# A change to a kernel

A Trainium2 kernel in raw Bass. Each change is traced through the code before it is run; then its result is given, and at the end why.

## The inputs

From the reference program:

~~~python
kernel_name = 'mk_gnn_preln_d4_gnn_r32_8c9f20'
~~~

The reference program's inputs, by name, type and shape:

~~~text
x: float32 [3125, 128]
src: int32 [100000]
dst: int32 [100000]
edge_type_4: int32 [100000]
L0_gnn_W_l1: float32 [128, 256]
L0_gnn_b_l1: float32 [256]
L0_gnn_W_r1: float32 [128, 256]
L0_gnn_W_l2: float32 [256, 128]
L0_gnn_b_l2: float32 [128]
L0_gnn_W_r2: float32 [256, 128]
L1_gnn_W_et: float32 [4, 128, 128]
L1_gnn_b_et: float32 [4, 128]
L1_gnn_W_ih: float32 [384, 128]
L1_gnn_b_ih: float32 [384]
L1_gnn_W_hh: float32 [384, 128]
L1_gnn_b_hh: float32 [384]
L1_gnn_i_w: float32 [128, 256]
L1_gnn_i_b: float32 [128]
L1_gnn_j_w: float32 [128, 128]
L1_gnn_j_b: float32 [128]
L2_gnn_W1: float32 [128, 128]
L2_gnn_b1: float32 [128]
L2_gnn_W2: float32 [128, 128]
L2_gnn_b2: float32 [128]
L3_gnn_W: float32 [128, 128]
L3_gnn_b: float32 [128]
~~~

## The kernel

This version passes the check below. Parts that the changes do not touch are left out, as marked.

~~~python
from contextlib import ExitStack
import concourse.bass as bass
from concourse import mybir
ALU = mybir.AluOpType
ACT = mybir.ActivationFunctionType
AX = mybir.AxisListType
F32, F16, BF16 = mybir.dt.float32, mybir.dt.float16, mybir.dt.bfloat16
I32, U8, F8 = mybir.dt.int32, mybir.dt.uint8, mybir.dt.float8e4
P = 128
N = 3125
D = 128
E = 100000
KT = 4
NB = (N + P - 1) // P
NLAST = N - (NB - 1) * P
CH = 448
NCH = (N + CH - 1) // CH
NT = NCH * CH
NP = NB * P
ER, EC = 125, 800
WD = 2
NW = NT // WD
WP = 112
WG = NW // WP
CAP = 128
CELL = (KT + 1) * NB * WD
TCELL = KT * NB * WD
GD = 32
GW = GD // WD
NG = NT // GD
GC = CH // GD
PIECE = NB * CH
EPS = 1e-5
OH = 4
OHW = 384
RING = 4
UNTYPED = KT
NQ = NB // 4 + 1
AGG = {"l0a": 0, "l0b": 1, "l2a": 2, "l2b": 3, "l3a": 4}
BLK = {"l0p": 0, "l0o": 1, "l2p": 2, "l2o": 3, "l3o": 4}
TR = {"l0h": 0, "l1h": 1, "l1t0": 2, "l1t1": 3, "l2h": 4}
DEG = {"deg0": 0, "deg2": 1, "deg3": 2}
LN = {"l0": 0, "l1": 1, "l2": 2, "l3": 3}
MULT_MAX = 16
class Chain:
    def __init__(self, eng, sem):
        self.eng, self.sem, self.n, self.i, self.m = eng, sem, 0, None, 0
    def __call__(self, ins):
        self.n += 1
        ins.then_inc(self.sem, 1)
        at = self.n if self.i is None else self.i * self.m + self.n
        self.eng.wait_ge(self.sem, at)
    def enter(self, i, m):
        self.i, self.m, self.start = i, m, self.n
    def leave(self, trips):
        assert self.n - self.start == self.m, (self.n - self.start, self.m)
        self.n, self.i = self.start + trips * self.m, None
def build(nc, a, out, packed, adj):
    ctx = ExitStack()
    with ctx:
        def sb(name, shape, dt):
            return ctx.enter_context(nc.sbuf_tensor(name, shape, dt))
        sems = {}
        def S(name):
            if name not in sems:
                sems[name] = ctx.enter_context(nc.semaphore(name))
            return sems[name]
        ctx.enter_context(nc.allow_non_contiguous_dma(reason="small bias columns and row heads"))
        ident = sb("ident", [P, P], F32)
        ones = sb("ones", [P, P], F32)
# ... lines 71 to 73 left out
        iota16 = sb("iota16", [P, CELL], F16)
# ... lines 75 to 80 left out
        T = sb("T", [P, 4 * NP], F32)
        T0, T1, T2, T3 = (T[:, i * NP:(i + 1) * NP] for i in range(4))
        ring = sb("ring", [P, RING, PIECE], U8)
        ring8 = ring[:, :, :].bitcast(F8).rearrange("p s (g h d) -> p s h g d", g=GC, h=NB)
        tmp = sb("tmp", [P, 11, CH], F32)
        keys = tmp[:, :, :].rearrange("p a b -> p (a b)")[:, 0:3 * NW].rearrange("p (q w) -> p q w", q=3)
        cntT = sb("cntT", [KT, NP], F32)
# ... lines 88 to 96 left out
        fl = sb("fl", [P, 8], F32)
        flag_i = sb("flag_i", [1, 1], I32)
# ... lines 99 to 101 left out
        pad_i = sb("pad_i", [1, CAP], I32)
# ... lines 103 to 108 left out
        WT = sb("WT", [D, 14, D], F32)
# ... lines 110 to 116 left out
        e_dst, e_src, e_typ = (T[0:ER, i * EC:(i + 1) * EC].bitcast(I32) for i in range(3))
# ... lines 118 to 120 left out
        WA = WG * CAP
        wa = [T[0:WP, i * WA:(i + 1) * WA] for i in range(7)]
        oh = ring[:, 0, 0:OH * OHW * 2].bitcast(F16).rearrange("p (s c) -> p s c", s=OH)
        stage = ring[:, 1:3, 0:(KT + 1) * NB * GD]
        stage8 = stage.bitcast(F8).rearrange("p s (c d) -> p s c d", d=GD)
        ps = ctx.enter_context(nc.psum_tensor("ps", [P, 8, 512], F32))
        adj_w = adj.rearrange("k c p (g b) -> p k c g b", g=GC)
        NSTEP = 3
        block = ctx.enter_context(nc.Block())
        @block.sync
        def _(sp):
            def gate(sem, value):
                sp.wait_ge(sem, value)
                sp.sem_inc(S("sp_passed"), 1)
            for t, name in ((e_dst, "dst"), (e_src, "src"), (e_typ, "edge_type_4")):
                sp.dma_start(t, a[name].rearrange("(r c) -> r c", c=EC)).then_inc(S("edges_in"), 16)
            sp.dma_start(rf_i[:, :], a["dst"].rearrange("(o r c) -> o r c", o=1, c=EC)[:, :, 0]).then_inc(S("heads_in"), 16)
            sp.wait_ge(S("pack_ready"), 2)
            sp.dma_start(packed[0:E].rearrange("(r c) -> r c", c=EC), e_dst).then_inc(S("packed_out"), 16)
            sp.dma_start(packed[E:E + CAP].rearrange("(o c) -> o c", o=1), pad_i[:, :]).then_inc(S("packed_out"), 16)
            sp.sem_inc(S("stage_free0"), 1)
            sp.sem_inc(S("stage_free1"), 1)
            with sp.Fori(0, NCH) as c:
                with sp.Fori(0, GC // 2) as j:
                    it = c * (GC // 2) + j
                    for s in range(2):
                        gate(S(f"stage_ready{s}"), it * (GW // 2) + GW // 2)
                        dst = adj_w[:, :, bass.ds(c, 1), bass.ds(j * 2 + s, 1), :]
                        sp.dma_start(dst, stage[:, s, :].rearrange("p (k c g b) -> p k c g b", k=KT + 1, c=1, g=1)
                                     ).then_inc(S(f"stage_out{s}"), 16)
                    for s in range(2):
                        sp.wait_ge(S(f"stage_out{s}"), it * 16 + 16)
                        sp.sem_inc(S(f"stage_free{s}"), 1)
            def untyped(name):
                def load(c, s, n):
                    gate(S(f"ag_mm{s}"), n)
                    sp.dma_start(ring[:, s:s + 1, :], adj[UNTYPED, c].rearrange("c p b -> p c b")).then_inc(S(f"ag_piece{s}"), 16)
                n0, n1 = AGG[name] * (NCH // 2 + 1), AGG[name] * (NCH // 2)
                with sp.Fori(0, NCH // 2) as i:
                    load(bass.ds(i * 2, 1), 0, i + n0 + 1)
                    load(bass.ds(i * 2 + 1, 1), 1, i + n1 + 1)
                load(slice(NCH - 1, NCH), 0, n0 + NCH // 2 + 1)
            def typed(step):
                with sp.Fori(0, NCH) as c:
                    for k in range(KT):
                        gate(S(f"ty_mm{k}"), c + step * NCH + 1)
                        sp.dma_start(ring[:, k:k + 1, :], adj[k, bass.ds(c, 1)].rearrange("c p b -> p c b")).then_inc(S(f"ty_piece{k}"), 16)
            for s in range(2):
                sp.sem_inc(S(f"ag_mm{s}"), 1)
            for k in range(KT):
                sp.sem_inc(S(f"ty_mm{k}"), 1)
            untyped("l0a")
            untyped("l0b")
            sp.wait_ge(S("ag_mm0"), 1 + 2 * (NCH // 2 + 1))
            sp.wait_ge(S("ag_mm1"), 1 + 2 * (NCH // 2))
            for step in range(NSTEP):
                typed(step)
            for k in range(2):
                sp.wait_ge(S(f"ty_mm{k}"), 1 + NSTEP * NCH)
            untyped("l2a")
            untyped("l2b")
            untyped("l3a")
            sp.wait_ge(S("l3_out"), NQ)
            sp.dma_start(out[0:(NB - 1) * P, :].rearrange("(b p) d -> p b d", p=P), x_nm[:, 0:NB - 1, :]).then_inc(S("stored"), 16)
            sp.dma_start(out[(NB - 1) * P:N, :], x_nm[0:NLAST, NB - 1, :]).then_inc(S("stored"), 16)
            sp.wait_ge(S("stored"), 32)
        @block.gpsimd
        def _(pool):
            g = nc.gpsimd
            g.iota(iota_i[:, :], [[1, CELL]], base=0, channel_multiplier=0).then_inc(S("consts"), 1)
            g.iota(wbase_i[:, :], [[WD * WP, WG]], base=0, channel_multiplier=WD).then_inc(S("consts"), 1)
            g.memset(ident[:, :], 0.0).then_inc(S("ident_zero"), 1)
            pool.wait_ge(S("ident_zero"), 1)
            g.affine_select(out=ident[:, :], in_=ident[:, :], compare_op=ALU.not_equal, fill=1.0, base=0,
                            pattern=[[-1, P]], channel_multiplier=1).then_inc(S("ident"), 1)
            pool.wait_ge(S("rowidx"), 1)
            for w in range(WG):
                if w >= 4:
                    pool.wait_ge(S("row_used"), w - 3)
                pool.indirect_dma_start(out=rows_i[w % 4], out_offset=None, in_=a["dst"].rearrange("(r c) -> r c", c=EC),
                                        in_offset=bass.IndirectOffsetOnAxis(ap=small_i[0:WP, 0, w:w + 1], axis=0)
                                        ).then_inc(S(f"row_in{w % 4}"), 16)
            pool.wait_ge(S("startidx"), 1)
            pool.wait_ge(S("packed_out"), 32)
            for w in range(WG):
                pool.indirect_dma_start(out=wa[0][:, w * CAP:(w + 1) * CAP].bitcast(I32), out_offset=None,
                                        in_=packed.rearrange("(e o) -> e o", o=1),
                                        in_offset=bass.IndirectOffsetOnAxis(ap=small_i[0:WP, 1, w:w + 1], axis=0)
                                        ).then_inc(S("windows_in"), 16)
        @block.tensor
        def _(pe):
            mm = nc.tensor.matmul
            pe.wait_ge(S("heads"), 1)
            pe.wait_ge(S("ones"), 1)
            mm(ps[:, 0, 0:ER], ones[0:1, :], rf[:, :], start=True, stop=True).then_inc(S("heads_mm"), 1)
            pe.wait_ge(S("ident"), 1)
            pe.wait_ge(S("raw_in"), 16 * 6)
            for q in range(4):
# ... lines 219 to 246 left out
            with pe.Fori(0, NG // 2) as i:
                for s in range(2):
                    for w in range(GW):
# ... lines 250 to 252 left out
                        if half == 0:
                            pe.wait_ge(S(f"pair_free{bank}"), i * (GW // 4) + n // 8 + 1)
                        if w == 0:
                            pe.wait_ge(S(f"rowsum_free{s}"), i + 1)
                        mm(ps[:, bank, half * CELL:(half + 1) * CELL], oh[:, slot, 0:P], oh[:, slot, P:P + CELL],
                           start=True, stop=True)
                        t = mm(ps[:, 4 + s, w:w + 1], oh[:, slot, 0:P], ones16[:, 0:1], start=True, stop=True)
                        t.then_inc(S("oh_free"), 1)
            def degree_row(name):
                n0 = DEG[name] * NCH
                for c in range(NCH):
                    if n0 + c >= 2:
                        pe.wait_ge(S("deg_used"), n0 + c - 1)
                    mm(ps[:, 6 + c % 2, 0:CH], ones[0:KT, :], cntT[:, c * CH:(c + 1) * CH], start=True, stop=True
                       ).then_inc(S("deg_mm"), 1)
            pe.wait_ge(S("pairs_done"), 1)
            degree_row("deg0")
            for b in range(NB):
                t = mm(ps[:, 5, b:b + 1], cntT[:, b * P:(b + 1) * P], ones[0:KT, 0:1], start=True, stop=True)
            t.then_inc(S("degn"), 1)
            pe.wait_ge(S("fl_a"), 1)
            mm(ps[0:1, 4, 0:1], fl[0:WP, 0:1], ones[0:WP, 0:1], start=True, stop=True)
            nc.tensor.transpose(ps[0:1, 4, 128:256], fl[:, 1:2], ident[:, :]).then_inc(S("fl_b"), 1)
            def transposes(name, src, wait):
                wait()
                n0 = TR[name] * NQ
                for q in range(NQ):
                    if n0 + q >= 2:
                        pe.wait_ge(S("tr_copied"), n0 + q - 1)
                    for b in range(4 * q, min(4 * q + 4, NB)):
                        t = nc.tensor.transpose(ps[:, 6 + q % 2, (b % 4) * P:(b % 4 + 1) * P], src(b), ident[:, :])
                    t.then_inc(S("tr_mm"), 1)
            def accumulate(bank, slot, parts, src):
                for b in range(NB):
                    for r in range(parts):
                        t = mm(ps[:, bank, 0:CH].rearrange("p (g d) -> p g d", d=GD), src(b, r), ring8[:, slot, b],
                               start=(b == 0 and r == 0), stop=(b == NB - 1 and r == parts - 1))
                return t
            def gate(sem, value):
                pe.wait_ge(sem, value)
                pe.sem_inc(S("pe_passed"), 1)
            def untyped(name, parts, src, wait):
                wait()
                turns = (AGG[name] * (NCH // 2 + 1), AGG[name] * (NCH // 2))
                def chunk(s, i):
                    gate(S(f"ag_piece{s}"), (i + turns[s] + 1) * 16)
                    gate(S(f"ag_bank{s}"), i + turns[s] + 1)
                    accumulate(s, s, parts, src).then_inc(S(f"ag_mm{s}"), 1)
                with pe.Fori(0, NCH // 2) as i:
                    for s in range(2):
                        chunk(s, i)
                chunk(0, NCH // 2)
            def blocks(name, ready, terms, bank0=2):
                n0 = BLK[name] * NQ
                for q in range(NQ):
                    ready(q)
                    if n0 + q >= 2:
                        pe.wait_ge(S("blk_used"), n0 + q - 1)
                    for b in range(4 * q, min(4 * q + 4, NB)):
                        ts = terms(b)
                        for j, (l, r) in enumerate(ts):
                            t = mm(ps[:, bank0 + q % 2, (b % 4) * P:(b % 4 + 1) * P], l, r,
                                   start=(j == 0), stop=(j == len(ts) - 1))
                    t.then_inc(S("blk_mm"), 1)
            def once(*waits):
                def f(q=0):
                    if q == 0:
                        for s, v in waits:
                            pe.wait_ge(S(s), v)
                return f
            def blk(Tb):
                return lambda b: Tb[:, b * P:(b + 1) * P]
            f16 = lambda b, r: op[:, b, r, :]
            b16 = lambda b, r: opb[:, b, r, :]
            transposes("l0h", lambda b: hn[:, b, :], once(("ln_ln", 1), ("flag", 1), ("deg_used", NCH)))
            untyped("l0a", 2, f16, once(("ln_op", 1)))
            pe.wait_ge(S("ag_post"), NCH)
            pe.wait_ge(S("tr_copied"), NQ)
            with pe.Fori(0, NCH) as c:
                for m in range(2):
# ... lines 333 to 341 left out
            degree_row("deg2")
            pe.wait_ge(S("deg_used"), 2 * NCH)
            transposes("l1h", lambda b: hn[:, b, :], once(("ln_ln", 2)))
            for step in range(NSTEP):
                pe.wait_ge(S("ln_op"), 2)
                pe.wait_ge(S("tr_copied"), (step + 2) * NQ)
                with pe.Fori(0, NCH) as i:
                    c = i + step * NCH
                    for k in range(KT):
                        gate(S(f"ty_piece{k}"), c * 16 + 16)
                        gate(S(f"ty_bank{k % 2}"), c * 2 + k // 2 + 1)
                        accumulate(k % 2, k, 2, f16).then_inc(S(f"ty_mm{k}"), 1)
                    mm(ps[:, 2, 0:CH], bet[:, :], cntT[:, bass.ds(i * CH, CH)], start=True, stop=False)
                    for k in range(KT):
                        pe.wait_ge(S("ty_sum"), c * KT + k + 1)
                        t = mm(ps[:, 2, 0:CH], WT[:, ET + k, :], tmp[:, k, :], start=False, stop=(k == KT - 1))
                    t.then_inc(S("gru_msg"), 1)
# ... lines 359 to 363 left out
                    pe.wait_ge(S("gru_a"), c + 1)
                    mm(ps[:, 3, 0:CH], WT[:, IH + 0, :], tmp[:, 4, :], start=False, stop=True).then_inc(S("gru_mm"), 1)
                    mm(ps[:, 4, 0:CH], WT[:, IH + 1, :], tmp[:, 4, :], start=False, stop=True).then_inc(S("gru_mm"), 1)
                    mm(ps[:, 6, 0:CH], WT[:, IH + 2, :], tmp[:, 4, :], start=True, stop=True).then_inc(S("gru_mm"), 1)
                if step < NSTEP - 1:
                    transposes(f"l1t{step}", blk(T1), once(("gru_h", (step + 1) * NCH + 1)))
# ... lines 370 to 380 left out
                    t = mm(ov, ones[0:1, :], brow[:, BJ, :], start=False, stop=True)
                t.then_inc(S("l1o_mm"), 1)
            transposes("l2h", lambda b: hn[:, b, :], once(("ln_ln", 3)))
            untyped("l2a", 2, f16, once(("ln_op", 3)))
            pe.wait_ge(S("ag_post"), 3 * NCH)
            with pe.Fori(0, NCH) as c:
                pe.wait_ge(S("l2d_bank"), c + 1)
                mm(ps[:, 2, 0:CH], w1[:, :], T1[:, bass.ds(c * CH, CH)], start=True, stop=True).then_inc(S("l2d"), 1)
            blocks("l2p", once(("l2d_done", NCH)), lambda b: [(blk(T2)(b), w2[:, :])])
            untyped("l2b", 3, b16, once(("l2p_op", 1)))
            blocks("l2o", once(("ag_post", 4 * NCH)), lambda b: [(blk(T1)(b), ident[:, :]), (ones[0:1, :], brow[:, B2, :])])
            degree_row("deg3")
            untyped("l3a", 2, f16, once(("ln_op", 4)))
            blocks("l3o", once(("ag_post", 5 * NCH)), lambda b: [(blk(T1)(b), WT[:, W3, :]), (ones[0:1, :], brow[:, B3, :])])
        @block.scalar
        def _(act):
            A = nc.scalar.activation
# ... lines 398 to 451 left out
            act.sem_inc(S("pairs_done"), 1)
            act.wait_ge(S("degn"), 1)
            A(dis_nm[:, :], ps[:, 5, 0:NB], ACT.Sqrt, bias=ones[:, 0:1]).then_inc(S("degn_root"), 1)
            def layernorm(name):
                n = LN[name] + 1
                act.wait_ge(S("ln_centred"), n)
                A(T3, hn[:, :, :].rearrange("p a b -> p (a b)"), ACT.Square).then_inc(S("ln_squared"), 1)
                act.wait_ge(S("ln_var"), n)
                A(st[:, 2, :], st[:, 1, :], ACT.Sqrt, bias=epsc[:, 0:1], scale=1.0 / D).then_inc(S("ln_std"), 1)
            def copy_blocks(name, dst):
                for q in range(NQ):
                    n = min(4, NB - 4 * q) * P
                    act.wait_ge(S("tr_mm"), TR[name] * NQ + q + 1)
                    A(dst(q, n), ps[:, 6 + q % 2, 0:n], ACT.Copy).then_inc(S("tr_copied"), 1)
# ... lines 466 to 520 left out
            with act.Fori(0, NCH) as c:
                act.wait_ge(S("l2d"), c + 1)
                A(T2[:, bass.ds(c * CH, CH)], ps[:, 2, 0:CH], ACT.Identity, bias=bcol[:, 8:9]).then_inc(S("l2d_bias"), 1)
                act.wait_ge(S("l2d_bias"), c + 1)
                act.sem_inc(S("l2d_bank"), 1)
            layernorm("l3")
        @block.vector
        def _(dve):
            v = nc.vector
            link = Chain(dve, S("dve_chain"))
            v.memset(ones[:, :], 1.0).then_inc(S("ones"), 1)
            link(v.memset(ones16[:, :], 1.0))
            link(v.memset(epsc[:, :], EPS))
            link(v.memset(pad_i[:, :], 4095 << 14))
            v.memset(x_nm[:, NB - 1, :], 0.0).then_inc(S("x_pad"), 1)
            v.memset(cntT[:, :], 0.0).then_inc(S("cnt_pad"), 1)
            dve.wait_ge(S("consts"), 2)
            v.tensor_copy(iota16[:, :], iota_i[:, :])
# ... lines 539 to 542 left out
            link(v.tensor_scalar(e_dst, e_dst, 14, None, ALU.logical_shift_left))
            link(v.tensor_scalar(e_typ, e_typ, 12, None, ALU.logical_shift_left))
            link(v.tensor_tensor(e_dst, e_dst, e_typ, ALU.bitwise_or))
            v.tensor_tensor(e_dst, e_dst, e_src, ALU.bitwise_or).then_inc(S("pack_ready"), 2)
            dve.wait_ge(S("heads_mm"), 1)
            v.tensor_copy(rfb[:, :], ps[:, 0, 0:ER]).then_inc(S("heads_copied"), 1)
            dve.wait_ge(S("heads_copied"), 1)
            for w in range(WG):
# ... lines 551 to 553 left out
            link(v.tensor_scalar(small[0:WP, 1, :], small[0:WP, 0, :], -1.0, 0.0, ALU.add, ALU.max))
            v.tensor_copy(small_i[0:WP, 0, :], small[0:WP, 1, :]).then_inc(S("rowidx"), 1)
            for w in range(WG):
                dve.wait_ge(S(f"row_in{w % 4}"), 16 * (w // 4 + 1))
# ... lines 558 to 561 left out
            link(v.scalar_tensor_tensor(out=small[0:WP, 3, :], in0=small[0:WP, 1, :], scalar=float(EC), in1=small[0:WP, 2, :],
                                        op0=ALU.mult, op1=ALU.add))
            v.tensor_copy(small_i[0:WP, 1, :], small[0:WP, 3, :]).then_inc(S("startidx"), 1)
            pk, lo, ct, cu, ty, rel, m = wa[0], wa[6], wa[1], wa[2], wa[3], wa[4], wa[5]
            I = lambda t: t.bitcast(I32)
# ... lines 567 to 600 left out
            with dve.Fori(0, NG // 2) as i:
                for s in range(2):
                    for w in range(GW):
# ... lines 604 to 611 left out
                        if s == 1 and w == GW // 2:
                            dve.wait_ge(S("oh_free"), i * (2 * GW) + GW + OH)
                            v.tensor_reduce(rowmax[:, bass.ds(i * 2, 1)], ps[:, 4, 0:GW], AX.X, ALU.max).then_inc(S("rowsum_free0"), 1)
                dve.wait_ge(S("oh_free"), i * (2 * GW) + 2 * GW + OH)
                v.tensor_reduce(rowmax[:, bass.ds(i * 2 + 1, 1)], ps[:, 5, 0:GW], AX.X, ALU.max).then_inc(S("rowsum_free1"), 1)
            dve.wait_ge(S("rowsum_free0"), NG // 2 + 1)
            dve.wait_ge(S("rowsum_free1"), NG // 2 + 1)
            v.tensor_reduce(fl[:, 1:2], rowmax[:, :], AX.X, ALU.max).then_inc(S("fl_a"), 1)
            def mean_row(name):
                n0 = DEG[name] * NCH
                for c in range(NCH):
                    cc = slice(c * CH, (c + 1) * CH)
                    dve.wait_ge(S("deg_mm"), n0 + c + 1)
                    v.tensor_scalar(row[:, cc], ps[:, 6 + c % 2, 0:CH], 1.0, None, ALU.max).then_inc(S("deg_used"), 1)
                    dve.wait_ge(S("deg_used"), n0 + c + 1)
                    link(v.reciprocal(row[:, cc], row[:, cc]))
            mean_row("deg0")
# ... lines 629 to 631 left out
            link(v.reciprocal(dis_nm[:, :], dis_nm[:, :]))
            dve.wait_ge(S("w_in"), 16 * 16)
            link(v.tensor_tensor(brz[:, :], bcol[:, 2:4], bcol[:, 5:7], ALU.add))
            dve.wait_ge(S("fl_b"), 1)
            link(v.tensor_scalar(fl[0:1, 2:3], ps[0:1, 4, 0:1], float(E), None, ALU.is_equal))
            link(v.tensor_reduce(fl[0:1, 3:4], ps[0:1, 4, 128:256], AX.X, ALU.max))
            link(v.tensor_scalar(fl[0:1, 4:5], fl[0:1, 3:4], float(MULT_MAX), None, ALU.is_le))
            link(v.tensor_tensor(fl[0:1, 5:6], fl[0:1, 2:3], fl[0:1, 4:5], ALU.mult))
            v.tensor_copy(flag_i[:, :], fl[0:1, 5:6]).then_inc(S("flag"), 1)
            for Tb in (T0, T1, T2, T3):
                t = v.memset(Tb[:, NT:NP], 0.0)
            t.then_inc(S("t_pads"), 1)
            dve.wait_ge(S("t_pads"), 1)
            hn2 = hn[:, :, :].rearrange("p a b -> p (a b)")
            def wide(col):
                return col.unsqueeze(2).broadcast_to([P, NB, D])
            def layernorm(name, scale=None):
                link(v.tensor_reduce(st[:, 0, :], x_nm[:, :, :], AX.X, ALU.add))
                link(v.tensor_scalar(st[:, 0, :], st[:, 0, :], 1.0 / D, None, ALU.mult))
                v.tensor_tensor(hn[:, :, :], x_nm[:, :, :], wide(st[:, 0, :]), ALU.subtract).then_inc(S("ln_centred"), 1)
                dve.wait_ge(S("ln_squared"), LN[name] + 1)
                v.tensor_reduce(st[:, 1, :], T3.rearrange("p (a b) -> p a b", b=D), AX.X, ALU.add).then_inc(S("ln_var"), 1)
                dve.wait_ge(S("ln_std"), LN[name] + 1)
                link(v.reciprocal(st[:, 3, :], st[:, 2, :]))
                link(v.tensor_tensor(hn[:, :, :], hn[:, :, :], wide(st[:, 3, :]), ALU.mult))
                t = v.tensor_scalar(hn2, hn2, 0.0, None, ALU.max)
                if scale is not None:
                    link(t)
                    t = v.tensor_tensor(hn[:, :, :], hn[:, :, :], wide(scale), ALU.mult)
                t.then_inc(S("ln_ln"), 1)
                dve.wait_ge(S("ln_ln"), LN[name] + 1)
                link(v.tensor_copy(op[:, :, 0, :], hn[:, :, :]))
                v.tensor_tensor(op[:, :, 1, :], hn[:, :, :], op[:, :, 0, :], ALU.subtract).then_inc(S("ln_op"), 1)
            def post(name, row, add=None):
                at = AGG[name] * NCH
                turns = (AGG[name] * (NCH // 2 + 1), AGG[name] * (NCH // 2))
                def chunk(s, i, c):
                    n = c + at + 1
                    dve.wait_ge(S(f"ag_mm{s}"), i + turns[s] + 2)
                    cc = bass.ds(c * CH, CH)
                    if add is None:
                        t = v.tensor_tensor(T1[:, cc], ps[:, s, 0:CH], row[:, cc], ALU.mult)
                    else:
                        v.tensor_tensor(T1[:, cc], ps[:, s, 0:CH], add[:, cc], ALU.add).then_inc(S("self_loop"), 1)
                        dve.wait_ge(S("self_loop"), c + 1)
                        t = v.tensor_tensor(T1[:, cc], T1[:, cc], row[:, cc], ALU.mult)
                    t.then_inc(S("ag_post"), 1)
                    dve.wait_ge(S("ag_post"), n)
                    dve.sem_inc(S(f"ag_bank{s}"), 1)
                with dve.Fori(0, NCH // 2) as i:
                    for s in range(2):
                        chunk(s, i, i * 2 + s)
                chunk(0, NCH // 2, NCH - 1)
            def split3(b0, n, q3):
                o = lambda r: opb[:, b0:b0 + n, r, :]
                h = hn[:, b0:b0 + n, :]
                link(v.tensor_copy(o(0), q3))
                link(v.tensor_tensor(h, q3, o(0), ALU.subtract))
                link(v.tensor_copy(o(1), h))
                return v.tensor_tensor(o(2), h, o(1), ALU.subtract)
            def quads(name, f):
                for q in range(NQ):
                    n = min(4, NB - 4 * q)
                    dve.wait_ge(S("blk_mm"), BLK[name] * NQ + q + 1)
                    f(q, n, 4 * q, ps[:, 2 + q % 2, 0:n * P].rearrange("p (b d) -> p b d", d=D)).then_inc(S("blk_used"), 1)
                    dve.wait_ge(S("blk_used"), BLK[name] * NQ + q + 1)
            add_x = lambda q, n, b0, p3: v.tensor_tensor(x_nm[:, b0:b0 + n, :], x_nm[:, b0:b0 + n, :], p3, ALU.add)
            for s in range(2):
# ... lines 700 to 709 left out
            for c in range(NCH):
                dve.wait_ge(S("deg2_root"), c + 1)
                v.reciprocal(row[:, c * CH:(c + 1) * CH], row[:, c * CH:(c + 1) * CH]).then_inc(S("deg_used"), 1)
            layernorm("l1")
            dve.wait_ge(S("tr_copied"), (TR["l1h"] + 1) * NQ)
            for step in range(NSTEP):
                with dve.Fori(0, NCH) as i:
                    link.enter(i, 4)
                    c = i + step * NCH
                    hc = T1[:, bass.ds(i * CH, CH)]
# ... lines 720 to 723 left out
                    dve.wait_ge(S("gru_mm"), c * 3 + 3)
                    v.tensor_tensor(pre, t1, ps[:, 6, 0:CH], ALU.add).then_inc(S("gru_pre"), 1)
                    dve.wait_ge(S("gru_n"), c + 1)
                    link(v.tensor_tensor(t2, hc, nt, ALU.subtract))
# ... lines 728 to 732 left out
                if step < NSTEP - 1:
                    for q in range(NQ):
                        n = min(4, NB - 4 * q)
                        dve.wait_ge(S("high"), step * NQ + q + 1)
                        v.tensor_tensor(op[:, 4 * q:4 * q + n, 1, :], ps[:, 6 + q % 2, 0:n * P].rearrange("p (b d) -> p b d", d=D),
                                        op[:, 4 * q:4 * q + n, 0, :], ALU.subtract).then_inc(S("tr_copied"), 1)
# ... lines 739 to 762 left out
            v.tensor_tensor(opb[:, :, 2, :], T3b, opb[:, :, 1, :], ALU.subtract).then_inc(S("l2p_op"), 1)
# ... lines 764 to 775 left out
INPUTS = ["x", "src", "dst", "edge_type_4", "L0_gnn_W_l1", "L0_gnn_b_l1", "L0_gnn_W_r1", "L0_gnn_W_l2", "L0_gnn_b_l2",
# ... lines 777 to 779 left out
def kernel(**inputs):
# ... lines 781 to 785 left out
    arrays, aps = {}, {}
    for name in INPUTS:
        arr = _np.ascontiguousarray(inputs[name])
        arrays[f"in_{name}"] = arr
        aps[name] = nc.dram_tensor(f"in_{name}", arr.shape, _mybir.dt.from_np(arr.dtype), kind="ExternalInput").ap()
    out = nc.dram_tensor("out_0", (N, D), _mybir.dt.float32, kind="ExternalOutput").ap()
    packed = nc.dram_tensor("packed_edges", (E + CAP,), _mybir.dt.int32, kind="Internal").ap()
    adj = nc.dram_tensor("adjacency", (KT + 1, NCH, P, PIECE), _mybir.dt.uint8, kind="Internal").ap()
    build(nc, aps, out, packed, adj)
    r = _run(nc, [arrays], core_ids=[0])
    return r.results[0]["out_0"]
~~~

## The check

Each version is built for the chip and then run in the instruction-level simulator with its race detector on. The run must end, and the outputs must be finite and agree with the reference within bounds. A version can fail by a data race, a semaphore race, a deadlock, NaN or inf, wrong values, a read of memory that it has not written, or a refusal by the build. The simulator fills memory that was never written with NaN and refuses most reads of bytes that still belong to an earlier tile. The race detector takes semaphore waits and drains, with what follows from them, as order. Queue order serves between TensorE's matmuls and transposes, except in the row-tile case below; on another engine it does not order a compute instruction's write after an earlier compute instruction's read, whatever the distance. It also counts as data races, when nothing orders them, two engines on one PSUM bank and 32-partition quadrant, reads included; two matmuls from different row tiles of one tiling mode into one bank and quadrant; and two Pool instructions in which different Q7 cores both read or both write the same 16 partitions, the cores being counted from each operand's start partition. A wait on an engine's compute instruction covers its earlier compute instructions. Most reads of SBUF or PSUM bytes last written under another tensor's name are refused, padding included.

## Change 1, to the kernel above

~~~diff
--- before.py
+++ after.py
@@ -41,6 +41,9 @@
 TR = {"l0h": 0, "l1h": 1, "l1t0": 2, "l1t1": 3, "l2h": 4}
 DEG = {"deg0": 0, "deg2": 1, "deg3": 2}
 LN = {"l0": 0, "l1": 1, "l2": 2, "l3": 3}
+GP = {"count": 0, "l0a": 1, "l0b": 2, "l1s0": 3, "l1s1": 7, "l1s2": 11, "l2a": 15, "l2b": 16, "l3a": 17}
+GCALL = list(GP)
+FORCE_GENERAL = False
 MULT_MAX = 16
 class Chain:
     def __init__(self, eng, sem):
@@ -55,7 +58,7 @@
     def leave(self, trips):
         assert self.n - self.start == self.m, (self.n - self.start, self.m)
         self.n, self.i = self.start + trips * self.m, None
-def build(nc, a, out, packed, adj):
+def build(nc, a, out, packed, adj, table, sums):
     ctx = ExitStack()
     with ctx:
         def sb(name, shape, dt):
@@ -123,6 +126,22 @@
         oh = ring[:, 0, 0:OH * OHW * 2].bitcast(F16).rearrange("p (s c) -> p s c", s=OH)
         stage = ring[:, 1:3, 0:(KT + 1) * NB * GD]
         stage8 = stage.bitcast(F8).rearrange("p s (c d) -> p s c d", d=GD)
+        ring_b = ring[:, :, :].rearrange("p s b -> p (s b)")
+        at = [0]
+        def carve(cols, dt, rows=P):
+            size = cols * (2 if dt == F16 else 4)
+            at[0] += size
+            return ring_b[0:rows, at[0] - size:at[0]].bitcast(dt)
+        g_out = carve(NT, F32)
+        g_iota = carve(NT, F32, ER)
+        g_hot = carve(NT, F16, ER)
+        g_src, g_dst, g_typ = (carve(EC, I32, ER) for _ in range(3))
+        g_x = carve(3 * D, F16, ER)
+        g_idx = carve(1, I32, ER)
+        g_thot = carve(KT, F16, ER)
+        g_zero = carve(CH, F16)
+        g_key = tmp[0:ER, 0:2, :].rearrange("p a b -> p (a b)")[:, 0:EC]
+        ringf = ring[:, :, 0:4 * CH].bitcast(F32)
         ps = ctx.enter_context(nc.psum_tensor("ps", [P, 8, 512], F32))
         adj_w = adj.rearrange("k c p (g b) -> p k c g b", g=GC)
         NSTEP = 3
@@ -151,10 +170,36 @@
                     for s in range(2):
                         sp.wait_ge(S(f"stage_out{s}"), it * 16 + 16)
                         sp.sem_inc(S(f"stage_free{s}"), 1)
+            sp.wait_ge(S("flag"), 1)
+            fast = sp.value_load(flag_i[:, :], min_val=0, max_val=1)
+            def general(name, ready, types=1):
+                with sp.If(fast < 1):
+                    for sem, n in ready:
+                        sp.wait_ge(S(sem), n)
+                    call = GCALL.index(name)
+                    if name != "count":
+                        sp.dma_start(table.rearrange("(b p) f -> p b f", p=P), op[:, :, :, :].rearrange("p b r d -> p b (r d)")
+                                     ).then_inc(S("g_table"), 16)
+                    for t, e in ((g_src, "src"), (g_dst, "dst"), (g_typ, "edge_type_4")):
+                        sp.dma_start(t, a[e].rearrange("(r c) -> r c", c=EC)).then_inc(S("g_edges"), 16)
+                    if name != "count":
+                        sp.wait_ge(S("g_table"), 16 * call)
+                        sp.sem_inc(S("g_rows"), 1)
+                        for k in range(types):
+                            sp.wait_ge(S("g_evac"), GP[name] + k + 1)
+                            sp.dma_start(sums[k].rearrange("c p d -> p c d"), g_out.rearrange("p (c d) -> p c d", d=CH)
+                                         ).then_inc(S("g_sums"), 16)
+                            sp.wait_ge(S("g_sums"), 16 * (GP[name] + k))
+            def piece(k, c, slot, sem):
+                with sp.If(fast > 0):
+                    sp.dma_start(ring[:, slot:slot + 1, :], adj[k, c].rearrange("c p b -> p c b")).then_inc(S(sem), 16)
+                with sp.Else():
+                    sp.dma_start(ringf[:, slot:slot + 1, :], sums[k % KT, c].rearrange("c p d -> p c d")).then_inc(S(sem), 16)
+            general("count", [("stage_free0", NG // 2 + 1), ("stage_free1", NG // 2 + 1)])
             def untyped(name):
                 def load(c, s, n):
                     gate(S(f"ag_mm{s}"), n)
-                    sp.dma_start(ring[:, s:s + 1, :], adj[UNTYPED, c].rearrange("c p b -> p c b")).then_inc(S(f"ag_piece{s}"), 16)
+                    piece(UNTYPED, c, s, f"ag_piece{s}")
                 n0, n1 = AGG[name] * (NCH // 2 + 1), AGG[name] * (NCH // 2)
                 with sp.Fori(0, NCH // 2) as i:
                     load(bass.ds(i * 2, 1), 0, i + n0 + 1)
@@ -164,21 +209,28 @@
                 with sp.Fori(0, NCH) as c:
                     for k in range(KT):
                         gate(S(f"ty_mm{k}"), c + step * NCH + 1)
-                        sp.dma_start(ring[:, k:k + 1, :], adj[k, bass.ds(c, 1)].rearrange("c p b -> p c b")).then_inc(S(f"ty_piece{k}"), 16)
+                        piece(k, bass.ds(c, 1), k, f"ty_piece{k}")
             for s in range(2):
                 sp.sem_inc(S(f"ag_mm{s}"), 1)
             for k in range(KT):
                 sp.sem_inc(S(f"ty_mm{k}"), 1)
+            general("l0a", [("ln_op", 1)])
             untyped("l0a")
+            general("l0b", [("blk_used", NQ)])
             untyped("l0b")
             sp.wait_ge(S("ag_mm0"), 1 + 2 * (NCH // 2 + 1))
             sp.wait_ge(S("ag_mm1"), 1 + 2 * (NCH // 2))
             for step in range(NSTEP):
+                general(f"l1s{step}", [("ln_op", 2), ("tr_copied", (step + 2) * NQ)] +
+                        [(f"ty_mm{k}", 1 + step * NCH) for k in range(KT)], KT)
                 typed(step)
             for k in range(2):
                 sp.wait_ge(S(f"ty_mm{k}"), 1 + NSTEP * NCH)
+            general("l2a", [("ln_op", 3)])
             untyped("l2a")
+            general("l2b", [("l2p_op", 1)])
             untyped("l2b")
+            general("l3a", [("ln_op", 4)])
             untyped("l3a")
             sp.wait_ge(S("l3_out"), NQ)
             sp.dma_start(out[0:(NB - 1) * P, :].rearrange("(b p) d -> p b d", p=P), x_nm[:, 0:NB - 1, :]).then_inc(S("stored"), 16)
@@ -207,6 +259,21 @@
                                         in_=packed.rearrange("(e o) -> e o", o=1),
                                         in_offset=bass.IndirectOffsetOnAxis(ap=small_i[0:WP, 1, w:w + 1], axis=0)
                                         ).then_inc(S("windows_in"), 16)
+            pool.wait_ge(S("flag"), 1)
+            fast = pool.value_load(flag_i[:, :], min_val=0, max_val=1)
+            with pool.If(fast < 1):
+                for name, first in GP.items():
+                    pool.wait_ge(S("g_edges"), 48 * (GCALL.index(name) + 1))
+                    g.iota(g_iota.bitcast(I32), [[1, NT]], base=0, channel_multiplier=0).then_inc(S("g_iota"), 1)
+                    if name == "count":
+                        continue
+                    pool.wait_ge(S("g_rows"), GCALL.index(name))
+                    for k in range(KT if name.startswith("l1") else 1):
+                        with pool.Fori(0, EC) as e:
+                            pool.wait_ge(S("g_idx"), e + (first + k) * EC + 1)
+                            pool.sem_inc(S("pool_passed"), 1)
+                            pool.indirect_dma_start(out=g_x, out_offset=None, in_=table,
+                                                    in_offset=bass.IndirectOffsetOnAxis(ap=g_idx, axis=0)).then_inc(S("g_x"), 16)
         @block.tensor
         def _(pe):
             mm = nc.tensor.matmul
@@ -258,6 +325,36 @@
                            start=True, stop=True)
                         t = mm(ps[:, 4 + s, w:w + 1], oh[:, slot, 0:P], ones16[:, 0:1], start=True, stop=True)
                         t.then_inc(S("oh_free"), 1)
+            pe.wait_ge(S("pairs_done"), 1)
+            pe.wait_ge(S("fl_a"), 1)
+            mm(ps[0:1, 4, 0:1], fl[0:WP, 0:1], ones[0:WP, 0:1], start=True, stop=True)
+            nc.tensor.transpose(ps[0:1, 4, 128:256], fl[:, 1:2], ident[:, :]).then_inc(S("fl_b"), 1)
+            pe.wait_ge(S("flag"), 1)
+            fast = pe.value_load(flag_i[:, :], min_val=0, max_val=1)
+            def general(name, parts, f8view=None, types=1):
+                with pe.If(fast < 1):
+                    pe.wait_ge(S("g_zero"), GCALL.index(name) + 1)
+                    for k in range(types):
+                        n = GP[name] + k
+                        if n:
+                            pe.wait_ge(S("g_evac"), n)
+                        rows = KT if name == "count" else P
+                        for c in range(NCH):
+                            mm(ps[0:rows, c, 0:CH], g_zero[:, 0:rows], g_zero[:, :], start=True, stop=False, skip_group_check=True)
+                        with pe.Fori(0, EC) as e:
+                            pe.wait_ge(S("g_hot"), e + n * EC + 1)
+                            pe.sem_inc(S("pe_passed"), 1)
+                            if name != "count":
+                                pe.wait_ge(S("g_x"), e * 16 + ((n - 1) * EC + 1) * 16)
+                                pe.sem_inc(S("pe_passed"), 1)
+                            x = g_x.bitcast(f8view) if f8view is not None else g_x
+                            for r in range(parts):
+                                lhs = g_thot if name == "count" else x[:, r * D:(r + 1) * D]
+                                for c in range(NCH):
+                                    t = mm(ps[0:rows, c, 0:CH], lhs, g_hot[:, c * CH:(c + 1) * CH], start=False, stop=False,
+                                           skip_group_check=True)
+                            t.then_inc(S("g_mm"), 1)
+            general("count", 1)
             def degree_row(name):
                 n0 = DEG[name] * NCH
                 for c in range(NCH):
@@ -265,14 +362,10 @@
                         pe.wait_ge(S("deg_used"), n0 + c - 1)
                     mm(ps[:, 6 + c % 2, 0:CH], ones[0:KT, :], cntT[:, c * CH:(c + 1) * CH], start=True, stop=True
                        ).then_inc(S("deg_mm"), 1)
-            pe.wait_ge(S("pairs_done"), 1)
             degree_row("deg0")
             for b in range(NB):
                 t = mm(ps[:, 5, b:b + 1], cntT[:, b * P:(b + 1) * P], ones[0:KT, 0:1], start=True, stop=True)
             t.then_inc(S("degn"), 1)
-            pe.wait_ge(S("fl_a"), 1)
-            mm(ps[0:1, 4, 0:1], fl[0:WP, 0:1], ones[0:WP, 0:1], start=True, stop=True)
-            nc.tensor.transpose(ps[0:1, 4, 128:256], fl[:, 1:2], ident[:, :]).then_inc(S("fl_b"), 1)
             def transposes(name, src, wait):
                 wait()
                 n0 = TR[name] * NQ
@@ -282,22 +375,26 @@
                     for b in range(4 * q, min(4 * q + 4, NB)):
                         t = nc.tensor.transpose(ps[:, 6 + q % 2, (b % 4) * P:(b % 4 + 1) * P], src(b), ident[:, :])
                     t.then_inc(S("tr_mm"), 1)
-            def accumulate(bank, slot, parts, src):
-                for b in range(NB):
-                    for r in range(parts):
-                        t = mm(ps[:, bank, 0:CH].rearrange("p (g d) -> p g d", d=GD), src(b, r), ring8[:, slot, b],
-                               start=(b == 0 and r == 0), stop=(b == NB - 1 and r == parts - 1))
-                return t
+            def accumulate(bank, slot, parts, src, sem):
+                with pe.If(fast > 0):
+                    for b in range(NB):
+                        for r in range(parts):
+                            t = mm(ps[:, bank, 0:CH].rearrange("p (g d) -> p g d", d=GD), src(b, r), ring8[:, slot, b],
+                                   start=(b == 0 and r == 0), stop=(b == NB - 1 and r == parts - 1))
+                    t.then_inc(S(sem), 1)
+                with pe.Else():
+                    mm(ps[:, bank, 0:CH], ident[:, :], ringf[:, slot, :], start=True, stop=True).then_inc(S(sem), 1)
             def gate(sem, value):
                 pe.wait_ge(sem, value)
                 pe.sem_inc(S("pe_passed"), 1)
             def untyped(name, parts, src, wait):
                 wait()
+                general(name, parts, BF16 if parts == 3 else None)
                 turns = (AGG[name] * (NCH // 2 + 1), AGG[name] * (NCH // 2))
                 def chunk(s, i):
                     gate(S(f"ag_piece{s}"), (i + turns[s] + 1) * 16)
                     gate(S(f"ag_bank{s}"), i + turns[s] + 1)
-                    accumulate(s, s, parts, src).then_inc(S(f"ag_mm{s}"), 1)
+                    accumulate(s, s, parts, src, f"ag_mm{s}")
                 with pe.Fori(0, NCH // 2) as i:
                     for s in range(2):
                         chunk(s, i)
@@ -325,7 +422,7 @@
             f16 = lambda b, r: op[:, b, r, :]
             b16 = lambda b, r: opb[:, b, r, :]
             transposes("l0h", lambda b: hn[:, b, :], once(("ln_ln", 1), ("flag", 1), ("deg_used", NCH)))
-            untyped("l0a", 2, f16, once(("ln_op", 1)))
+            untyped("l0a", 2, f16, once(("ln_op", 1), ("tr_copied", NQ)))
             pe.wait_ge(S("ag_post"), NCH)
             pe.wait_ge(S("tr_copied"), NQ)
             with pe.Fori(0, NCH) as c:
@@ -345,12 +442,13 @@
             for step in range(NSTEP):
                 pe.wait_ge(S("ln_op"), 2)
                 pe.wait_ge(S("tr_copied"), (step + 2) * NQ)
+                general(f"l1s{step}", 2, None, KT)
                 with pe.Fori(0, NCH) as i:
                     c = i + step * NCH
                     for k in range(KT):
                         gate(S(f"ty_piece{k}"), c * 16 + 16)
                         gate(S(f"ty_bank{k % 2}"), c * 2 + k // 2 + 1)
-                        accumulate(k % 2, k, 2, f16).then_inc(S(f"ty_mm{k}"), 1)
+                        accumulate(k % 2, k, 2, f16, f"ty_mm{k}")
                     mm(ps[:, 2, 0:CH], bet[:, :], cntT[:, bass.ds(i * CH, CH)], start=True, stop=False)
                     for k in range(KT):
                         pe.wait_ge(S("ty_sum"), c * KT + k + 1)
@@ -381,7 +479,7 @@
                     t = mm(ov, ones[0:1, :], brow[:, BJ, :], start=False, stop=True)
                 t.then_inc(S("l1o_mm"), 1)
             transposes("l2h", lambda b: hn[:, b, :], once(("ln_ln", 3)))
-            untyped("l2a", 2, f16, once(("ln_op", 3)))
+            untyped("l2a", 2, f16, once(("ln_op", 3), ("tr_copied", 5 * NQ)))
             pe.wait_ge(S("ag_post"), 3 * NCH)
             with pe.Fori(0, NCH) as c:
                 pe.wait_ge(S("l2d_bank"), c + 1)
@@ -390,7 +488,7 @@
             untyped("l2b", 3, b16, once(("l2p_op", 1)))
             blocks("l2o", once(("ag_post", 4 * NCH)), lambda b: [(blk(T1)(b), ident[:, :]), (ones[0:1, :], brow[:, B2, :])])
             degree_row("deg3")
-            untyped("l3a", 2, f16, once(("ln_op", 4)))
+            untyped("l3a", 2, f16, once(("ln_op", 4), ("deg_used", 3 * NCH)))
             blocks("l3o", once(("ag_post", 5 * NCH)), lambda b: [(blk(T1)(b), WT[:, W3, :]), (ones[0:1, :], brow[:, B3, :])])
         @block.scalar
         def _(act):
@@ -532,6 +630,7 @@
             link(v.memset(ones16[:, :], 1.0))
             link(v.memset(epsc[:, :], EPS))
             link(v.memset(pad_i[:, :], 4095 << 14))
+            link(v.memset(op[:, :, 2, :], 0.0))
             v.memset(x_nm[:, NB - 1, :], 0.0).then_inc(S("x_pad"), 1)
             v.memset(cntT[:, :], 0.0).then_inc(S("cnt_pad"), 1)
             dve.wait_ge(S("consts"), 2)
@@ -617,6 +716,49 @@
             dve.wait_ge(S("rowsum_free0"), NG // 2 + 1)
             dve.wait_ge(S("rowsum_free1"), NG // 2 + 1)
             v.tensor_reduce(fl[:, 1:2], rowmax[:, :], AX.X, ALU.max).then_inc(S("fl_a"), 1)
+            dve.wait_ge(S("fl_b"), 1)
+            link(v.tensor_scalar(fl[0:1, 2:3], ps[0:1, 4, 0:1], float(E), None, ALU.is_equal))
+            link(v.tensor_reduce(fl[0:1, 3:4], ps[0:1, 4, 128:256], AX.X, ALU.max))
+            link(v.tensor_scalar(fl[0:1, 4:5], fl[0:1, 3:4], float(MULT_MAX), None, ALU.is_le))
+            link(v.tensor_tensor(fl[0:1, 5:6], fl[0:1, 2:3], fl[0:1, 4:5], ALU.mult))
+            v.tensor_copy(flag_i[:, :], fl[0:1, 5:6]).then_inc(S("flag"), 1)
+            dve.wait_ge(S("flag"), 1)
+            fast = dve.value_load(flag_i[:, :], min_val=0, max_val=1)
+            g_link = Chain(dve, S("g_chain"))
+            def general(name, types=1):
+                with dve.If(fast < 1):
+                    dve.wait_ge(S("g_edges"), 48 * (GCALL.index(name) + 1))
+                    dve.wait_ge(S("g_iota"), GCALL.index(name) + 1)
+                    if name == "count":
+                        dve.sem_inc(S("g_mm"), 1)
+                    g_link(v.tensor_copy(g_iota, g_iota.bitcast(I32)))
+                    g_link(v.tensor_copy(g_dst.bitcast(F32), g_dst))
+                    g_link(v.tensor_copy(g_typ.bitcast(F32), g_typ))
+                    v.memset(g_zero, 0.0).then_inc(S("g_zero"), 1)
+                    for k in range(types):
+                        n = GP[name] + k
+                        if types > 1:
+                            g_link(v.tensor_scalar(g_key, g_typ.bitcast(F32), float(k), 4096.0, ALU.not_equal, ALU.mult))
+                            g_link(v.tensor_tensor(g_key, g_key, g_dst.bitcast(F32), ALU.add))
+                        else:
+                            g_link(v.tensor_copy(g_key, g_dst.bitcast(F32)))
+                        with dve.Fori(0, EC) as e:
+                            dve.wait_ge(S("g_mm"), e + n * EC + 1)
+                            v.tensor_copy(g_idx, g_src[:, bass.ds(e, 1)]).then_inc(S("g_idx"), 1)
+                            if name == "count":
+                                v.tensor_scalar(g_thot, iota16[0:ER, 0:KT], g_typ.bitcast(F32)[:, bass.ds(e, 1)], None, ALU.is_equal)
+                            v.tensor_scalar(g_hot, g_iota, g_key[:, bass.ds(e, 1)], None, ALU.is_equal).then_inc(S("g_hot"), 1)
+                        dve.wait_ge(S("g_mm"), (n + 1) * EC + 1)
+                        if n > 1:
+                            dve.wait_ge(S("g_sums"), 16 * (n - 1))
+                        for c in range(NCH):
+                            if name == "count":
+                                t = v.tensor_copy(cntT[:, c * CH:(c + 1) * CH], ps[0:KT, c, 0:CH])
+                            else:
+                                t = v.tensor_copy(g_out[:, c * CH:(c + 1) * CH], ps[:, c, 0:CH])
+                        t.then_inc(S("g_evac"), 1)
+                        dve.wait_ge(S("g_evac"), n + 1)
+            general("count")
             def mean_row(name):
                 n0 = DEG[name] * NCH
                 for c in range(NCH):
@@ -632,12 +774,6 @@
             link(v.reciprocal(dis_nm[:, :], dis_nm[:, :]))
             dve.wait_ge(S("w_in"), 16 * 16)
             link(v.tensor_tensor(brz[:, :], bcol[:, 2:4], bcol[:, 5:7], ALU.add))
-            dve.wait_ge(S("fl_b"), 1)
-            link(v.tensor_scalar(fl[0:1, 2:3], ps[0:1, 4, 0:1], float(E), None, ALU.is_equal))
-            link(v.tensor_reduce(fl[0:1, 3:4], ps[0:1, 4, 128:256], AX.X, ALU.max))
-            link(v.tensor_scalar(fl[0:1, 4:5], fl[0:1, 3:4], float(MULT_MAX), None, ALU.is_le))
-            link(v.tensor_tensor(fl[0:1, 5:6], fl[0:1, 2:3], fl[0:1, 4:5], ALU.mult))
-            v.tensor_copy(flag_i[:, :], fl[0:1, 5:6]).then_inc(S("flag"), 1)
             for Tb in (T0, T1, T2, T3):
                 t = v.memset(Tb[:, NT:NP], 0.0)
             t.then_inc(S("t_pads"), 1)
@@ -663,6 +799,7 @@
                 link(v.tensor_copy(op[:, :, 0, :], hn[:, :, :]))
                 v.tensor_tensor(op[:, :, 1, :], hn[:, :, :], op[:, :, 0, :], ALU.subtract).then_inc(S("ln_op"), 1)
             def post(name, row, add=None):
+                general(name)
                 at = AGG[name] * NCH
                 turns = (AGG[name] * (NCH // 2 + 1), AGG[name] * (NCH // 2))
                 def chunk(s, i, c):
@@ -713,6 +850,7 @@
             layernorm("l1")
             dve.wait_ge(S("tr_copied"), (TR["l1h"] + 1) * NQ)
             for step in range(NSTEP):
+                general(f"l1s{step}", KT)
                 with dve.Fori(0, NCH) as i:
                     link.enter(i, 4)
                     c = i + step * NCH
@@ -791,6 +929,8 @@
     out = nc.dram_tensor("out_0", (N, D), _mybir.dt.float32, kind="ExternalOutput").ap()
     packed = nc.dram_tensor("packed_edges", (E + CAP,), _mybir.dt.int32, kind="Internal").ap()
     adj = nc.dram_tensor("adjacency", (KT + 1, NCH, P, PIECE), _mybir.dt.uint8, kind="Internal").ap()
-    build(nc, aps, out, packed, adj)
+    table = nc.dram_tensor("operand_rows", (NP, 3 * D), _mybir.dt.float16, kind="Internal").ap()
+    sums = nc.dram_tensor("general_sums", (KT, NCH, P, CH), _mybir.dt.float32, kind="Internal").ap()
+    build(nc, aps, out, packed, adj, table, sums)
     r = _run(nc, [arrays], core_ids=[0])
     return r.results[0]["out_0"]
~~~

### Trace

1. Hunks in order.
- GP, GCALL and FORCE_GENERAL are added; `build` takes `table` and `sums`.
- Views of `ring` (g_out to g_zero, ringf) and of `tmp` (g_key) are added.
- SP waits `flag`, loads `fast`, and gets `general` and `piece` (an If/Else around the ring loads).
- Pool waits `flag` and gets an If with iota and gathers.
- PE gets the fl matmuls earlier (bank 4), a `flag` wait, `general` (banks 0 to 6), an If/Else in `accumulate`, and extra waits for l0a, l2a and l3a.
- DVE gets a memset of `op[:, :, 2, :]`, the flag block ahead of mean_row, and `general`.
- The host allocates two DRAM tensors.

2. Constants: NB=25, NP=3200, NCH=7, NT=3136, NQ=7, PIECE=11200, so ring has 44800 bytes per partition. The carve adds 12544+12544+6272+9600+768+4+8+896 = 42636 bytes. It fits, every offset is a multiple of 4, and no SBUF is allocated. ringf takes 1792 bytes of each 11200-byte slot, and both divide by 4.

3. Which branch runs? `flag_i` is the product of "count equals E" and "maximum of the row sums in `rowmax` at most 16". The version before used the adjacency alone and agreed with the reference. Lost edges, or a multiplicity that fp8 cannot hold, would have damaged that result, so flag is expected to be 1. Every `If(fast < 1)` body is then skipped and `If(fast > 0)` is taken. FORCE_GENERAL is read by no printed line.

4. Who writes `flag_i` before the loads? DVE's `v.tensor_copy(flag_i...).then_inc(S("flag"), 1)`; SP, Pool, PE and DVE each wait `flag` >= 1 before `value_load`. No printed line rewrites flag_i. The four loads are ordered.

5. Can the earlier flag block deadlock? PE waits pairs_done (ACT, after its evacuation loop), then fl_a (DVE, after the row maxima), then issues the two bank 4 operations and fl_b. DVE waits fl_b directly after issuing fl_a. PE then waits flag, which DVE reaches without anything further from PE. SP waits flag only after its staging loop, and the flag chain needs nothing later from SP. No cycle appears.

6. Bank 4: DVE's earlier reads of `ps[:, 4, 0:GW]` precede fl_a, which waits both rowsum_free semaphores at 50. PE writes after fl_a, and DVE reads after fl_b. PE starts degree_row (banks 6 and 7) after flag, which follows those reads. Two start=True operations in one bank clear bits only, as the Trainium skill's PSUM page states for first_mm, so the first result stays readable.

7. The flag used to come later, after DVE waited degn_root and w_in. Did some reader rely on that? PE's l0h transposes waited `("ln_ln", 1), ("flag", 1), ("deg_used", NCH)`. ln_ln comes from layernorm l0 on DVE, which the printed order puts after the degn_root wait implied by the dis_nm reciprocal, after the w_in wait and after t_pads. So ln_ln still covers ACT's read of bank 5 and the weight loads for PE. Other engines' uses in left-out lines cannot be judged; in the printed ones only PE waited flag.

8. The `link` counts: the four fl links move ahead of mean_row and one memset link is added. Chain counts in program order, and each wait is its own position, so the numbers stay consistent. Inside `link.enter(i, 4)` nothing changes. g_link has its own semaphore and is called only inside skipped Ifs, so the skip cannot starve a `link` wait.

9. `v.memset(op[:, :, 2, :], 0.0)`: the declaration of op is left out. opb has r = 2 in printed code, and `b16` reads it, so three parts are indicated if opb is a view of op. The memset is linked, hence ordered before later DVE writes, and no printed read comes before it.

10. `piece` on the fast path: the gate stays outside, and the load and its +16 are as before. Trip 0 of l0a: gate ag_mm0 >= 1, load slot 0, ag_piece0 = 16. Trip 2: gate 3. Last: gate 0+3+1 = 4, piece 64. PE waits (i+0+1)*16, giving 16 to 64. They match. Exactly one arm executes, so the counts cannot double. Slot 0 held `oh` and slots 1 and 2 held `stage`; the stage_out waits and now flag precede the first load.

11. `accumulate`: then_inc moved into the If on the last matmul. The fast arm gives one increment per chunk, as before. Queue order between TensorE writes to one bank is unchanged. The Else arm is fp32 ident by fp32 ringf with 448 columns, within one bank.

12. New PE waits. l0a: tr_copied >= 7. The l0h transposes already wait tr_copied up to n0+6-1 = 5, so ACT is inside its copy loop and finishes the last two once tr_mm reaches 7. l2a: n0 = 28; the last inner wait is 33, then 35 = 5*NQ. l3a: deg_used >= 21. degree_row deg3 waits up to 19 inside, and the DVE lines for deg3 are left out. `row` must be ready for `post("l3a")`, and the shape of mean_row runs through c = 6 from deg_mm alone, so 21 follows before DVE needs l3a.

13. Do the skipped bodies matter to the build? Zero matmuls: K = 128, M = 128 or 4, N = 448, fp16. Edge matmuls: 125 rows, fp16 or bf16 by fp16. DVE: int to float copies, is_equal with an fp32 [125,1] scalar, evacuation to fp32. Pool iota and gathers touch SBUF and DRAM only. DMA sums[k] and g_out agree: [128,7,448] both. table is [3200, 384], b·p = 25·128, matching op if it has three fp16 parts. No operand breaks an engine rule. Open are the builder's acceptance of `Else` on an engine and of skip_group_check, on which the Trainium skill does not say.

14. GP counts, in brief: call n begins at 0,1,2,3,7,11,15,16,17, agreeing with one pass per untyped call and four per typed step. At count, the DVE primer makes g_mm 1, and e = 0 waits 1; the last wait is 801. l0a waits 801 at e = 0. PE's g_x wait for n = 1 starts at 16. These are consistent, although not expected to run.

15. Weighing: no certain fault on the executed path. The riskiest change is the earlier flag, which stops covering degn_root and w_in for PE; `once(("ln_ln", 1), ...)` closes it. Remaining doubt lies in left-out lines and in builder acceptance of branches. The forecast is a pass.

Verdict before the run: it passes the check (chance of passing: 77 in 100).

### Result

The version failed with a data race.

~~~text
RaceCondition: Single-core race (core 0)
WRITE(cntT) without proper synchronization with prior op READ(cntT) which is PE instruction #8831, but this WRITE is only synchronized with PE instructions through #8830.
Prior Instruction I-1582 :  PE Matmult out=[dt.float32@ps_set+3072:[[4096, 128], [1, 448]]] in=[dt.float32@cntT_set:[[3200, 4], [1, 448]], dt.float32@ones_set:[[128, 4], [1, 128]]] start_tensor_calc=True stop_tensor_calc=True tile_size=(32, 128) tile_position=(0, 0)  update:S[deg_mm]++1
Current Instruction I-6626 : DVE TensorCopy wait:S[g_mm]>=801 out=[dt.float32@cntT_set:[[3200, 4], [1, 448]]] in=[dt.float32@ps_set:[[4096, 4], [1, 448]]] 
~~~

## Trying a fix

The message's current instruction is DVE's copy into `cntT` after `g_mm` >= 801, in the body of `general("count")`. The prior one is PE #8831: an output offset of 3072 = 6 * 512 is bank 6, so it is `degree_row("deg0")` at c = 0, reading `cntT`. Thus `fast` was 0, against step 3. PE's 800 trips raise the primed `g_mm` to 801, and that covers PE through #8830. PE then leaves `general` at once, while DVE still evacuates banks 0 to 6 into `cntT`. The added PE body never waits for `g_evac`. `degree_row` would also overwrite bank 6 under DVE. PE needs `g_evac` >= 1 before the first `deg0` matmul. The other calls already get that order from SP's `g_evac` wait through `ag_piece` or `ty_piece`, so the wait belongs after count.

~~~diff
--- before.py
+++ after.py
@@ -356,4 +356,6 @@
                             t.then_inc(S("g_mm"), 1)
             general("count", 1)
+            with pe.If(fast < 1):
+                pe.wait_ge(S("g_evac"), 1)
             def degree_row(name):
                 n0 = DEG[name] * NCH
~~~

DVE's last count copy raises `g_evac` to 1 without needing anything later from PE, so no cycle arises, and all seven copies precede `deg0`. The next `g_evac` increment needs PE's `g_mm` from l0a, so it is ordered after the new wait. The branch keeps the fast path free of a wait that nothing would raise. The risk is the eight later general calls, not yet reached: their ring overlays and banks recount well, but left-out lines bear on them. Chance of passing: 66 in 100.

The patched version stopped with an error in the simulator.

~~~text
RuntimeError: SWDGE semaphore #149 g_x would reach 65536 > 65535; the Pool sequencer keeps SWDGE ring wait targets in 16 bits — dma_reset and clear it, or inc_swdge_sem(mode="sub"), before then
~~~

### A second try, on top of the first

The first fault is gone: the run is past the count call, and a second fault that the race hid now shows. The message says that semaphore `g_x` would reach 65536, over the 65535 that the Pool sequencer can keep for an SWDGE ring wait. Each gather adds 16, so the limit falls at gather 4096. One pass has EC = 800 gathers; l0a, l0b and the first three types of l1s0 use 4000, and e = 95 of its fourth type is the 4096th. All 17 passes need 17 * 800 * 16 = 217600. The change put them all on one semaphore. Five passes take 64000, so four semaphores, chosen by (pass - 1) // 5 on Pool and PE alike, suffice. Pass numbers are Python constants. The message's alternative is `dma_reset` and clearing one semaphore. `g_idx`, `g_hot` and `g_mm` stay near 14400.

~~~diff
--- before.py
+++ after.py
@@ -274,5 +274,6 @@
                             pool.sem_inc(S("pool_passed"), 1)
                             pool.indirect_dma_start(out=g_x, out_offset=None, in_=table,
-                                                    in_offset=bass.IndirectOffsetOnAxis(ap=g_idx, axis=0)).then_inc(S("g_x"), 16)
+                                                    in_offset=bass.IndirectOffsetOnAxis(ap=g_idx, axis=0)
+                                                    ).then_inc(S(f"g_x{(first + k - 1) // 5}"), 16)
         @block.tensor
         def _(pe):
@@ -346,5 +347,5 @@
                             pe.sem_inc(S("pe_passed"), 1)
                             if name != "count":
-                                pe.wait_ge(S("g_x"), e * 16 + ((n - 1) * EC + 1) * 16)
+                                pe.wait_ge(S(f"g_x{(n - 1) // 5}"), e * 16 + ((n - 1) % 5 * EC + 1) * 16)
                                 pe.sem_inc(S("pe_passed"), 1)
                             x = g_x.bitcast(f8view) if f8view is not None else g_x
~~~

Pool's first + k equals PE's n, so both name the same semaphore: passes 1 to 5, 6 to 10, 11 to 15, then 16 and 17. The first wait on each is 16 and the largest is 64000, under 65535. One gather is in flight at a time, as before. Three more semaphores are taken, of a total the printed lines do not give. Steps l1s1 to l3a have not run yet and may hide another fault. Chance of passing: 73 in 100.

The patched version passed the check.

The run confirms both repairs together on the general branch; no printed message shows a run of the fast arms, and the patched version was not run on a chip. The `deg0` wait cures the race, and the four semaphores cure the count; no part of the change is given up. The first try's "never waits for `g_evac`" is false: `if n: pe.wait_ge(S("g_evac"), n)` waits in every pass but count. The divisor 5 suits EC = 800 and should follow EC.

## Why change 1 failed

The first rule is the check's: accesses by two engines to the same bytes, one of them a write, race unless waits or drains, with what follows from them, order them. Before the change there was no DVE count copy, and `pairs_done` preceded `degree_row`.

The second comes from the simulator's error: an SWDGE semaphore's count must stay within 16 bits until it is reset with `dma_reset` and cleared, or lowered with `inc_swdge_sem(mode="sub")`. Earlier, `windows_in` ended at 14·16 = 224.

A chip taking this branch could be harmed: degrees could come from stale `cntT`. The same matmul can also overwrite bank 6 before DVE evacuates it, and the Trainium skill's PSUM page makes overlapping access to one bank and quadrant an error (not run).

The trace in hindsight. Step 3 went wrong: "Every `If(fast < 1)` body is then skipped". It inferred the flag from the earlier kernel's success and treated that as settling which code the check would run. The messages show that the general branch ran; they do not show which factor of the flag was 0. The message names a DVE instruction inside that body. PE's number fits too: 3136 staging matmuls plus 7 + 5600 in the count make 8743, close to 8831.

Step 14 reached both places. It cited "the last wait is 801" without listing PE's waits between `general("count", 1)` and `degree_row("deg0")`; none is on `g_evac`, since the one in `general` stands at the head of a pass and waits for the pass before. It also checked where the `g_x` wait starts, 16, but not where 17 passes end, 217600. Step 13 checked the bodies' operands only.

Step 6 ordered bank 4 before `degree_row` but did not compare bank 6 with the evacuation, which reads banks 0 to 6. Step 8's "skipped Ifs", step 14's "not expected to run" and step 15's "no certain fault on the executed path" rested on step 3's false premise.

To carry over. When a change adds a fallback branch, trace it as if taken. For each result it hands to another engine, find the wait between that copy and the consumer's next reads and bank reuse, especially where the only such wait stands at the head of the next pass. Then carry each semaphore's count to its last trip and compare the total with its limit.
